# A change to a kernel

A Trainium2 kernel in Tile for eight cores. Each change is traced through the code before it is run; then its result is given, and at the end why.

## The inputs

From the reference program:

~~~python
kernel_name = 'mk_prb_d1_jaxref_r2_9d93a5'
~~~

The reference program's inputs, by name, type and shape, before any split over the cores:

~~~text
L0_attn_x: bfloat16 [2, 4096, 512]
L0_attn_A_ssm: bfloat16 [512, 16]
L0_attn_B_ssm: bfloat16 [512, 16]
L0_attn_C_ssm: bfloat16 [512, 16]
L0_attn_D_ssm: bfloat16 [512]
L0_attn_scale1: bfloat16 [512]
L0_attn_scale2: bfloat16 [512]
L0_attn_w1: bfloat16 [512, 2048]
L0_attn_b1: bfloat16 [2048]
L0_attn_w2: bfloat16 [2048, 512]
L0_attn_b2: bfloat16 [512]
L0_ffn_w_gate: bfloat16 [1408, 512]
L0_ffn_w_up: bfloat16 [1408, 512]
L0_ffn_w_down: bfloat16 [512, 1408]
~~~

## The kernel

This version passes the check below.

~~~python
import ml_dtypes
import numpy as np
import concourse.bass as bass
from concourse import mybir
from concourse.libnrt import (
    PhysicalAddress,
    get_dma_mask_from_physical,
    logical_to_physical_core_id,
)
BF = mybir.dt.bfloat16
F32 = mybir.dt.float32
U16 = mybir.dt.uint16
ALU = mybir.AluOpType
AF = mybir.ActivationFunctionType
AX = mybir.AxisListType.X
ET = mybir.EngineType
ALL = [list(range(8))]
def input_shard_spec():
    all8 = ("core_a", "core_b", "hbm")
    return {
        "L0_attn_x": ("core_a", ("core_b", "hbm"), None),
        "L0_attn_A_ssm": (all8, None),
        "L0_attn_B_ssm": (all8, None),
        "L0_attn_C_ssm": (all8, None),
        "L0_attn_D_ssm": (all8,),
        "L0_attn_scale1": (all8,),
        "L0_ffn_w_gate": ("core_a", ("core_b", "hbm")),
        "L0_ffn_w_up": ("core_a", ("core_b", "hbm")),
        "L0_ffn_w_down": (all8, None),
    }
def _consts():
    eye = np.eye(128, dtype=np.float32)
    mats = np.zeros((128, 128 + 128 + 8 + 512), np.float32)
    mats[:, 0:128] = eye
    mats[:, 128:256] = eye[::-1]
    for p in range(128):
        mats[p, 256 + p // 16] = 1.0
        for m in range(8):
            mats[p, 264 + m * 64:264 + (m + 1) * 64] = 1.0 if m == p // 16 else 0.0
    f = np.zeros((128, 20 + 128 + 129 + 128), np.float32)
    f[:, 0] = -np.arange(128)
    f[:, 2:4] = -1.0 / 512
    f[:, 4:6] = 1.0 / 512
    f[:, 6:8] = 1e-5
    f[:, 8:10] = 1e-6
    f[:, 10:14] = -0.5
    f[:, 14] = -1.0
    f[:, 15] = 1.0
    dt = np.exp(np.linspace(np.log(0.001), np.log(0.1), 16)).astype(np.float32)
    f[:, 20:148] = np.tile(dt, 8)[None]
    f[:, 148:277] = -np.arange(129, dtype=np.float32)[None]
    f[:, 277:405] = eye
    return mats.astype(ml_dtypes.bfloat16), f
def kernel(tc, ins, outs):
    nc = tc.nc
    full = lambda t: t[tuple(slice(None) for _ in t.shape)]
    ins = {k: full(v) for k, v in ins.items()}
    outs = [full(o) for o in outs]
    V, S, G, PE = nc.vector, nc.scalar, nc.gpsimd, nc.tensor
    x_d = ins["L0_attn_x"][0]
    out = outs[0].rearrange("b s d -> (b s) d")
    mats_np, f_np = _consts()
    mats_d = nc.inline_tensor(mats_np)
    f_d = nc.inline_tensor(f_np)
    kr_d = nc.dram_tensor("kr_d", [256, 64], BF)
    PIECES = [(c, 0, 512) for c in range(7)] + [(7, 0, 256), (7, 256, 256)]
    lands = [nc.dram_tensor(f"land{i}", [8, 128, n], BF) for i, (_, _, n) in enumerate(PIECES)]
    from contextlib import ExitStack
    with ExitStack() as es:
        P = es.enter_context(tc.sbuf_pool(name="main", bufs=1))
        ps = es.enter_context(tc.psum_pool(name="ps", bufs=1))
        es.enter_context(tc.manual_schedule(engines={ET.PE, ET.DVE, ET.Activation, ET.Pool, ET.SP}))
        def psum(tag, shape, dt=F32):
            bufs = {"gu": 4, "tp": 2, "mm": 2}[tag]
            return ps.tile(shape, dt, tag=tag, name=tag, bufs=bufs)
        def T(shape, dt=BF, name=None, tag=None, bufs=1):
            return P.tile(shape, dt, name=name, tag=tag or name, bufs=bufs)
        TT, TS = V.tensor_tensor, V.tensor_scalar
        GT = G.tensor_tensor
        act = S.activation
        NB = (24, 20)
        wraw = T([128, 11, 128], name="wraw", tag="w1")
        def load_w(n0, n1, engs):
            for a, k in enumerate(("w_gate", "w_up")):
                engs[a].dma_start(out=wraw[a * 64:(a + 1) * 64, n0:n1], in_=ins[f"L0_ffn_{k}"].rearrange("(n p) h -> p n h", p=64)[:, n0:n1])
        load_w(0, 6, (nc.sync, nc.scalar))
        xs = T([128, 8, 512], name="xs")
        xv = x_d.rearrange("(c p) d -> p c d", p=128)
        cm = T([128, mats_np.shape[1]], name="cm")
        cf = T([128, f_np.shape[1]], F32, name="cf")
        nc.sync.dma_start(out=xs[:, 0:2], in_=xv[:, 0:2])
        nc.sync.dma_start(out=cf[:], in_=f_d[:, :])
        load_w(6, 11, (nc.sync, nc.sync))
        nc.sync.dma_start(out=cm[:], in_=mats_d[:, :])
        nc.sync.dma_start(out=xs[:, 2:4], in_=xv[:, 2:4])
        nc.sync.dma_start(out=xs[:, 4:8], in_=xv[:, 4:8])
        ident, flip, mask8 = cm[:, 0:128], cm[:, 128:256], cm[:, 256:264]
        maskx = cm[:, 264:776]
        negj = cf[:, 0:1]
        cneg, c512, ceps, ceps6, chalf = (cf[:, 2 * i:2 * i + 2] for i in range(1, 6))
        cm1, c1 = cf[:, 14:15], cf[:, 15:16]
        dtr = cf[:, 20:148]
        iota, idf = cf[:, 148:277], cf[:, 277:405]
        abc = T([8, 3, 128], name="abc")
        for i, k in enumerate("ABC"):
            G.dma_start(out=abc[:, i], in_=ins[f"L0_attn_{k}_ssm"].rearrange("(g m) n -> g (m n)", m=8))
        s1g = T([8, 8], name="s1g")
        G.dma_start(out=s1g[:], in_=ins["L0_attn_scale1"].rearrange("(g m) -> g m", m=8))
        ds = T([1, 2, 64], name="ds")
        G.dma_start(out=ds[:, 0], in_=ins["L0_attn_D_ssm"].unsqueeze(0))
        G.dma_start(out=ds[:, 1], in_=ins["L0_attn_scale1"].unsqueeze(0))
        wgu_t = T([128, 11264], name="wgu", tag="wgu")
        wgu = [wgu_t[:, 0:8 * 768].rearrange("p (r f) -> p r f", r=8), wgu_t[:, 8 * 768:11264].rearrange("p (r f) -> p r f", r=8)]
        ur = T([128, 8, 512], name="ur", tag="ur")
        ucols = ur[:].rearrange("p r (c m) -> p m (r c)", m=64)
        yr = T([128, 8, 512], name="yr")
        x1v = lambda c: yr[:, :, c * 64:(c + 1) * 64]
        wd = T([128, 8, 704], name="wd")
        xnp = T([128, 8, 4, 16, 8], name="xnp")
        xqT = T([128, 4, 1024], name="xqT")
        us = T([128, 8, 8, 64], name="us", tag="us")
        vp = T([128, 8, 8, 128], name="vp", tag="big1")
        D0 = T([128, 8, 2, 32], F32, name="D0", tag="hT7")
        kr = T([128, 2, 64], name="kr")
        si = T([128, 8, 2, 32], name="si")
        def scales(amax, np_, n, tag, bufs=1):
            s = T([128, n], name=f"s_{tag}", bufs=bufs)
            r = T([128, n], name=f"r_{tag}", bufs=bufs)
            TS(s[0:np_], amax, 1.0 / 6.0, 1e-12, op0=ALU.mult, op1=ALU.max)
            yield
            with nc.allow_low_precision("block scale reciprocal"):
                V.reciprocal(r[0:np_], s[0:np_])
                yield
            return s, r
        def scales_to(s, r, amax):
            TS(s, amax, 1.0 / 6.0, 1e-12, op0=ALU.mult, op1=ALU.max)
            yield
            with nc.allow_low_precision("block scale reciprocal"):
                V.reciprocal(r, s)
                yield
        def round4(xr, m):
            TS(m.bitcast(U16), xr.bitcast(U16), 0x7FFF, None, op0=ALU.bitwise_and)
            yield
            TS(m, m, 64.0, 96.0, op0=ALU.mult, op1=ALU.max)
            yield
            TT(xr, xr, m, op=ALU.add)
            yield
            TT(xr, xr, m, op=ALU.subtract)
            yield
        def gather(i, dst, src):
            inc = cc.remote_dma_broadcast_einops(dst, src, remote_sem=cc.sems[i], repeat="R p f -> S p R f")
            cc.wait_inc(cc.sems[i], inc, acquire=[dst])
        def exchange(i, dst, src):
            inc = cc.remote_dma_broadcast_einops(dst, src, remote_sem=cc.sems[i], rearrange="R p S f -> S p R f")
            cc.wait_inc(cc.sems[i], inc, acquire=[dst])
        def run(*gens):
            live, vals = list(enumerate(gens)), [None] * len(gens)
            while live:
                nxt = []
                for i, g in live:
                    try:
                        next(g)
                        nxt.append((i, g))
                    except StopIteration as e:
                        vals[i] = e.value
                live = nxt
            return vals[0] if len(vals) == 1 else vals
        def w_quant(u, eng):
            c = NB[u] // 4
            raw = wraw[:, 6 * u:6 * u + c].rearrange("p n (b j) -> p (n b) j", j=16)
            wam = T([128, 48], F32, name="wam", bufs=2)
            V.tensor_reduce(wam[:, 0:8 * c], raw, axis=AX, op=ALU.max, apply_absolute_value=True)
            yield
            s, r = yield from scales(wam[:, 0:8 * c], 128, 8 * c, f"w{u}")
            e = c * 128
            wx = T([128, 768], name="wx", tag="sc0", bufs=2)
            wm = T([128, 768], name="wm", tag="sc1", bufs=2)
            wq = T([128, 768], name="wq", tag="sc2", bufs=2)
            TT(wx[:, 0:e].rearrange("p (b j) -> p b j", j=16), raw, r[:].unsqueeze(2).broadcast_to([128, 8 * c, 16]), op=ALU.mult)
            yield
            yield from round4(wx[:, 0:e], wm[:, 0:e])
            eng.tensor_tensor(wq[:, 0:e].rearrange("p (c j b) -> p c b j", b=8, j=16), wx[:, 0:e].rearrange("p (c b j) -> p c b j", b=8, j=16), s[:].rearrange("p (c b) -> p c b", b=8).unsqueeze(3).broadcast_to([128, c, 8, 16]), op=ALU.mult)
            yield
            return wq
        def w_send(u, wq, xr=None):
            c = NB[u] // 4
            wT = T([128, 2, 16, NB[u]], name="wT", tag=("hT3", "hT2")[u])
            tp = psum("tp", [128, c, 2, 64], BF)
            for n in range(c):
                PE.transpose(tp[:, n].rearrange("p a q -> p (a q)"), wq[:, n * 128:(n + 1) * 128], ident)
            if xr:
                x_tr(xr)
            for a in range(2):
                S.copy(wT[:, a].rearrange("p j (n b) -> p n b j", b=4), tp[:, :, a].rearrange("p n (b j) -> p n b j", b=4))
            gather(u, wgu[u], wT[:].rearrange("p a j b -> p (a j b)"))
        nm = T([128, 8], F32, name="nm")
        vs = T([128, 8], F32, name="vs")
        rstd = T([128, 8], F32, name="rstd")
        kk = T([128, 8], F32, name="kk")
        nb = T([128, 8], F32, name="nb")
        def ln_sum(g, ks=(0, 1)):
            for c in (2 * g + k for k in ks):
                junk = T([128, 512], name="junk", bufs=1)
                act(junk[:], xs[:, c], AF.Identity, scale=-1.0 / 512, accum_out=nm[:, c:c + 1])
        def ln_sq(g):
            for c in (2 * g, 2 * g + 1):
                junk = T([128, 512], name="junk", bufs=1)
                act(junk[:], xs[:, c], AF.Square, bias=nm[:, c:c + 1], accum_out=vs[:, c:c + 1])
            q = slice(2 * g, 2 * g + 2)
            GT(vs[:, q], vs[:, q], c512, op=ALU.mult)
            GT(rstd[:, q], vs[:, q], ceps, op=ALU.add)
            GT(rstd[:, q], rstd[:, q], chalf, op=ALU.pow)
            GT(nb[:, q], nm[:, q], rstd[:, q], op=ALU.mult)
        fks = {}
        def ln_k(g):
            q = slice(2 * g, 2 * g + 2)
            GT(kk[:, q], rstd[:, q], rstd[:, q], op=ALU.mult)
            GT(kk[:, q], kk[:, q], vs[:, q], op=ALU.mult)
            GT(kk[:, q], kk[:, q], ceps6, op=ALU.add)
            GT(kk[:, q], kk[:, q], chalf, op=ALU.pow)
            for c in (2 * g, 2 * g + 1):
                fks[c] = T([128, 128], name="fk", bufs=4)
                GT(fks[c][:], flip, kk[:, c:c + 1].broadcast_to([128, 128]), op=ALU.mult)
        def ln_xn(g, ks=(0, 1)):
            for c in (2 * g + k for k in ks):
                act(xnp[:, c], xs[:, c].rearrange("p (k b j) -> p k j b", b=8, j=16), AF.Identity, bias=nb[:, c:c + 1], scale=rstd[:, c:c + 1])
        xn_nat = lambda c: xnp[:, c].rearrange("p k j b -> p k b j")
        def flips(g, ks=(0, 1)):
            for c in (2 * g + k for k in ks):
                fp = psum("mm", [128, 512])
                PE.matmul(fp[:], fks[c][:], xnp[:, c].rearrange("p k j b -> p (k j b)"), start=True, stop=True)
                S.copy(us[:, :, c, :].rearrange("p (k s) (b j) -> p k s b j", s=2, j=16), fp[:].rearrange("p (k j s b) -> p k s b j", k=4, j=16, s=2))
        def x_quant(c, n):
            cs = slice(c, c + n)
            xam = T([128, 64], F32, name="xam", bufs=2)
            s, r = T([128, 64], name="s_x", bufs=2), T([128, 64], name="r_x", bufs=2)
            m = n * 32
            V.tensor_reduce(xam[:, 0:m].rearrange("p (k b) -> p k b", b=8), xnp[:, cs].rearrange("p c k j b -> p (c k) b j"), axis=AX, op=ALU.max, apply_absolute_value=True)
            yield
            yield from scales_to(s[:, 0:m], r[:, 0:m], xam[:, 0:m])
            xr = T([128, 1024], name="xr", tag="sc0", bufs=2)
            xm = T([128, 1024], name="xm", tag="sc1", bufs=2)
            e = n * 512
            xrv = xr[:, 0:e].rearrange("p (k j b) -> p k j b", j=16, b=8)
            bc = lambda t: t[:, 0:m].rearrange("p (k b) -> p k b", b=8).unsqueeze(2).broadcast_to([128, n * 4, 16, 8])
            TT(xrv, xnp[:, cs].rearrange("p c k j b -> p (c k) j b"), bc(r), op=ALU.mult)
            yield
            yield from round4(xr[:, 0:e], xm[:, 0:e])
            TT(xrv, xrv, bc(s), op=ALU.mult)
            yield
            return c, n, xr
        def x_tr(cnx):
            c, n, xr = cnx
            tp = psum("tp", [128, n, 4, 128], BF)
            for i in range(4 * n):
                PE.transpose(tp[:, i // 4, i % 4], xr[:, i * 128:(i + 1) * 128], ident)
            S.copy(xqT[:, :, c * 128:(c + n) * 128].rearrange("p k (c t) -> p c k t", c=n), tp[:])
        ea = T([8, 128], F32, name="ea", tag="o", bufs=2)
        ac = T([8, 2, 128], F32, name="ac")
        om = T([8, 128], F32, name="om")
        rea = T([8, 128], F32, name="rea", tag="o", bufs=2)
        arow = T([128, 2, 8], F32, name="arow")
        dA128 = T([128, 8], F32, name="dA128")
        mc = T([128, 8, 8], name="mc")
        dsum = T([1, 64], name="dsum")
        ek = T([128, 8, 130], name="ek", tag="hT5")
        toep = T([128, 128, 64], name="toep", tag="big0")
        def par_a():
            act(ea[:], abc[:, 0], AF.Exp)
            act(rea[:], abc[:, 0], AF.Exp, scale=-1.0)
            GT(ac[:, 0], ea[:], dtr[0:8], op=ALU.mult)
        def par_a2():
            act(om[:], ac[:, 0], AF.Exp, scale=-1.0)
            GT(rea[:], rea[:], abc[:, 1], op=ALU.mult)
            GT(rea[:], rea[:], abc[:, 2], op=ALU.mult)
            GT(rea[:].rearrange("g (m n) -> g m n", n=16), rea[:].rearrange("g (m n) -> g m n", n=16), s1g[:].unsqueeze(2).broadcast_to([8, 8, 16]), op=ALU.mult)
            GT(om[:], om[:], rea[:], op=ALU.mult)
        def par_a3():
            GT(ac[:, 1], rea[:], om[:], op=ALU.subtract)
            GT(dsum[:], ds[:, 0], ds[:, 1], op=ALU.mult)
        def par_b():
            arow_p = psum("mm", [128, 2, 8])
            for i in range(2):
                PE.transpose(arow_p[:, i], ac[:, i], idf[0:8, 0:8])
            S.copy(arow[:], arow_p[:])
            act(dA128[:], arow[:, 0], AF.Exp, scale=-128.0)
        def par_p():
            prod = T([128, 8, 129], F32, name="prod", tag="big0")
            GT(prod[:], iota.unsqueeze(1).broadcast_to([128, 8, 129]), arow[:, 0].unsqueeze(2).broadcast_to([128, 8, 129]), op=ALU.mult)
            GT(mc[:], mask8.unsqueeze(1).broadcast_to([128, 8, 8]), arow[:, 1].unsqueeze(2).broadcast_to([128, 8, 8]), op=ALU.mult)
            return prod
        def par_e(prod):
            act(ek[:, :, 0:129], prod[:], AF.Exp)
        def par_k():
            kp = psum("mm", [128, 64])
            for g in range(8):
                PE.matmul(kp[:, 8 * g:8 * g + 8], ek[:, g, 0:128], mc[:, g], start=(g == 0), stop=False)
            PE.matmul(kp[:], ident[0:1, :], dsum[:], start=False, stop=True)
            S.copy(kr[:, 0], kp[:])
            S.dma_start(out=kr_d[127:255, :], in_=kr[:, 0])
        def par_t():
            S.dma_start(out=toep[:].rearrange("p i m -> p (i m)"), in_=bass.AP(kr_d[:, :].tensor, 0, [[64, 128], [1, 8192]]))
        def par_c():
            vt = psum("tp", [128, 8, 128], BF)
            for g in range(8):
                PE.transpose(vt[:, g], ek[:, g, 0:128], ident)
            vpa = vp[:]
            vdiag = bass.AP(vpa.tensor, vpa.offset, [list(vpa.ap[0]), [1024, 8], [144, 8], [1, 16]])
            S.copy(vdiag, vt[:].rearrange("p g (m n) -> p g m n", n=16))
            G.tensor_copy(D0[:, :, :, 1:32], dA128[:].unsqueeze(2).unsqueeze(3).broadcast_to([128, 8, 2, 31]))
        so = T([128, 512], F32, name="so", tag="hT6")
        sm = T([128, 8, 8, 64], name="sm", tag="big1")
        def states():
            zp = psum("mm", [128, 8, 64])
            for g in range(8):
                for m in range(8):
                    PE.matmul(zp[:, g], vp[:, g, m], ucols[:, 8 * g + m], start=(g == 0 and m == 0), stop=(g == 7 and m == 7))
            V.tensor_tensor_scan(so[:], D0[:].rearrange("p a b c -> p (a b c)"), zp[:].rearrange("p a b -> p (a b)"), 0.0, op0=ALU.mult, op1=ALU.add)
            sov = so[:].rearrange("p (g b c) -> p g b c", g=8, b=2)
            for b in range(2):
                TT(si[:, :, b, 1:32], sov[:, :, b, 0:31], arow[:, 1].unsqueeze(2).broadcast_to([128, 8, 31]), op=ALU.mult)
            for g in range(8):
                TT(sm[:, g], si[:, g].rearrange("p b c -> p (b c)").unsqueeze(1).broadcast_to([128, 8, 64]), maskx.rearrange("p (m c) -> p m c", m=8), op=ALU.mult)
        def apply(ys, gs):
            ysv = ys[:].rearrange("p s c m -> p m (s c)")
            for g in gs:
                yp = psum(("mm", "gu")[g % 2], [128, 8, 64])
                for m in range(8):
                    PE.matmul(yp[:, m], toep[:, :, 8 * g + m], ucols[:, 8 * g + m], start=(m == 0), stop=False)
                PE.matmul(yp[:].rearrange("p m c -> p (m c)"), ek[:, g, 1:129], sm[:, g].rearrange("p m c -> p (m c)"), start=False, stop=True)
                S.copy(ysv[:, 8 * g:8 * g + 8], yp[:])
        def wd_quant():
            raw = wdraw[:].rearrange("p (b j) -> p b j", j=16)
            dam = T([128, 44], F32, name="dam")
            V.tensor_reduce(dam[:], raw, axis=AX, op=ALU.max, apply_absolute_value=True)
            yield
            s, r = yield from scales(dam[:], 128, 44, "d")
            dx = T([128, 704], name="dx", tag="sc0", bufs=2)
            dm = T([128, 704], name="dm", tag="sc1", bufs=2)
            dh = T([128, 704], name="dq", tag="sc2", bufs=2)
            TT(dx[:].rearrange("p (b j) -> p b j", j=16), raw, r[:].unsqueeze(2).broadcast_to([128, 44, 16]), op=ALU.mult)
            yield
            yield from round4(dx[:], dm[:])
            TT(dh[:].rearrange("p (j b) -> p b j", j=16), dx[:].rearrange("p (b j) -> p b j", j=16), s[:].unsqueeze(2).broadcast_to([128, 44, 16]), op=ALU.mult)
            yield
            return dh
        def wd_send(dq):
            wdT = T([128, 11, 64], name="wdT", tag="hT1")
            tp = psum("tp", [128, 11, 64], BF)
            for i in range(5):
                PE.transpose(tp[:, 2 * i:2 * i + 2].rearrange("p h r -> p (h r)"), dq[:, i * 128:(i + 1) * 128], ident)
            for h in range(2):
                hp = slice(64 * h, 64 * h + 64)
                PE.transpose(tp[hp, 10], dq[hp, 640:704], ident[hp, hp])
            S.copy(wdT[:], tp[:])
            gather(4, wd[:], wdT[:].rearrange("p a b -> p (a b)"))
        hs, hTs = {}, {}
        def gate_up(c, u, eng, *fill):
            if c not in hs:
                hs[c] = T([128, 1408], name="h", bufs=7)
            h = hs[c]
            for half in range(2):
                n = NB[u] * 16
                gp = psum("gu", [128, n])
                up = psum("gu", [128, n])
                for a, pt in enumerate((gp, up)):
                    for k in range(4):
                        PE.matmul(pt[:], xqT[:, k, c * 128:(c + 1) * 128], wgu[u][:, half * 4 + k, a * n:(a + 1) * n], start=(k == 0), stop=(k == 3))
                sg = T([128, 384], name="sg", bufs=5)
                act(sg[:, 0:n], gp[:], AF.Silu)
                ub = T([128, 384], name="ub", bufs=5)
                S.copy(ub[:, 0:n], up[:])
                hb = h[:].rearrange("p (f j b) -> p f j b", f=2, j=16)[:, half, :, 24 * u:24 * u + NB[u]]
                jb = lambda t: t[:, 0:n].rearrange("p (j b) -> p j b", j=16)
                eng.tensor_tensor(hb, jb(sg), jb(ub), op=ALU.mult)
                if half < len(fill) and fill[half]:
                    fill[half]()
        def h_quant(c, eng=None):
            h = hs[c]
            hm = T([128, 1408], name="hm", tag="sc1", bufs=2)
            am = T([128, 88], F32, name="am", bufs=2)
            V.tensor_reduce(am[:], h[:].rearrange("p (q j b) -> p q b j", q=2, j=16), axis=AX, op=ALU.max, apply_absolute_value=True)
            yield
            s, r = yield from scales(am[:], 128, 88, "h", bufs=2)
            hv = h[:].rearrange("p (q j b) -> p q j b", q=2, j=16)
            bc = lambda t: t[:].rearrange("p (q b) -> p q b", q=2).unsqueeze(2).broadcast_to([128, 2, 16, 44])
            TT(hv, hv, bc(r), op=ALU.mult)
            yield
            yield from round4(h[:], hm[:])
            (eng or G).tensor_tensor(hv, hv, bc(s), op=ALU.mult)
            yield
        def h_tr(c):
            h = hs[c]
            hT = hTs[c] = T([128, 11, 128], name=f"hT{c}")
            for lo, n in ((0, 6), (6, 5)):
                tp = psum("tp", [128, n, 128], BF)
                for i in range(n):
                    q, f = (lo + i) // 2, (lo + i) % 2
                    if lo + i < 10:
                        PE.transpose(tp[:, i], h[:, f * 704 + q * 128:f * 704 + q * 128 + 128], ident)
                    else:
                        for f in range(2):
                            PE.transpose(tp[64 * f:64 * f + 64, i], h[:, f * 704 + 640:f * 704 + 704], ident)
                S.copy(hT[:, lo:lo + n], tp[:])
        ss = T([128, 8], F32, name="ss")
        r2 = T([128, 8], F32, name="r2")
        def a_x1(hf):
            for c in range(4 * hf, 4 * hf + 4):
                yv = x1v(c).rearrange("p (k r) (b j) -> p k r b j", r=2, j=16)
                TT(yv, xnp[:, c].rearrange("p k j (r b) -> p k r b j", r=2), yv, op=ALU.add)
        def a_sq(c):
            junk = T([128, 512], name="junk")
            act(junk[:].rearrange("p (r m) -> p r m", r=8), x1v(c), AF.Square, accum_out=ss[:, c:c + 1])
        def a_r2(hf):
            sl = slice(4 * hf, 4 * hf + 4)
            GT(r2[:, sl], ss[:, sl], cf[:, 4:5].broadcast_to([128, 4]), op=ALU.mult)
            GT(r2[:, sl], r2[:, sl], cf[:, 8:9].broadcast_to([128, 4]), op=ALU.add)
            GT(r2[:, sl], r2[:, sl], cf[:, 10:14], op=ALU.pow)
        def a_h2(hf):
            h2s = []
            for c in range(4 * hf, 4 * hf + 4):
                h2 = T([128, 512], name="h2", tag=("sc0", "sc2")[c % 2], bufs=2)
                h2s.append(h2)
                TS(h2[:].rearrange("p (r m) -> p r m", r=8), x1v(c), r2[:, c:c + 1], None, op0=ALU.mult)
            return h2s
        def a_tr(hf, h2s, ks=range(4)):
            for k in ks:
                tp = psum("tp", [128, 4, 128], BF)
                for i in range(4):
                    PE.transpose(tp[:, i], h2s[i][:, k * 128:(k + 1) * 128], ident)
                act(h2T[:, k, hf * 512:(hf + 1) * 512], tp[:].rearrange("p i t -> p (i t)"), AF.Copy, scale=bs[:, 16 + k:17 + k])
        def a_res(c):
            rv = res[:, c].rearrange("p (r m) -> p r m", r=8)
            GT(res[:, c], xs[:, c], b2b[:], op=ALU.add)
            GT(rv, rv, x1v(c), op=ALU.add)
        gTs = {}
        def mm1(hf, fs):
            for f in fs:
                pt = psum("gu", [128, 512])
                for k in range(4):
                    PE.matmul(pt[:], w1[:, k, f * 128:(f + 1) * 128], h2T[:, k, hf * 512:(hf + 1) * 512], start=(k == 0), stop=(k == 3))
                act(gTs[hf][:, f], pt[:], AF.Gelu, bias=bs[:, f:f + 1])
        def outp(c, piece, lo, n):
            cs = slice(lo, lo + n)
            pt = psum("mm", [128, n])
            for f in range(16):
                PE.matmul(pt[:], gTs[c // 4][:, f, (c % 4) * 128:(c % 4 + 1) * 128], w2[:, f, cs], start=(f == 0), stop=False)
            for i in range(11):
                PE.matmul(pt[:], hTs[c][:, i], wd[:].rearrange("p r (i m) -> p i r m", m=64)[:, i, lo // 64:(lo + n) // 64], start=False, stop=(i == 10))
            o = T([128, n], name="o", bufs=2)
            TT(o[:], pt[:], res[:, c, cs], op=ALU.add)
            for arm in tc.SwitchCoreId([ET.Pool, ET.SP], n=128):
                rank = arm.logical % 8
                node = arm.node_id_4 & 1
                phys = lambda k: logical_to_physical_core_id(arm.logical - rank + k, node, trn_type="TRN2")
                if rank:
                    root = phys(0)
                    pa = PhysicalAddress.from_phys(root)
                    cc.remote_dma(lands[piece][rank, :, :], o[:], remote_sem=cc.sems[5 + piece], pid=pa.pnc, routing_id=pa.rid, dma_engine_mask=get_dma_mask_from_physical(arm.pa.phys, root))
                else:
                    if piece == 0:
                        cc.wait_entry_barrier(synchronizes=[l[:, :, :] for l in lands])
                    tot = sum(bin(get_dma_mask_from_physical(phys(k), arm.pa.phys)).count("1") for k in range(1, 8))
                    cc.wait_inc(cc.sems[5 + piece], tot, acquire=[lands[piece][:, :, :]])
                    nc.sync.dma_start(out=out[c * 128:(c + 1) * 128, cs], in_=o[:])
                    if n == 512:
                        ov = out.rearrange("(r c q p) d -> c q r (p d)", r=8, c=8, q=16)[c]
                        lv = lands[piece][1:8, :, :].rearrange("r (q p) d -> q r (p d)", q=16)
                    else:
                        ov = out[:, cs].rearrange("(r c p) d -> c p r d", r=8, c=8)[c]
                        lv = lands[piece][1:8, :, :].rearrange("r p d -> p r d")
                    nc.sync.dma_start(out=ov[:, 1:8], in_=lv)
        cc = es.enter_context(tc.collective(replica_groups=ALL, shared_outs=[wgu[0], wgu[1], ur[:], yr[:], wd[:], *[l[:, :, :] for l in lands]], sems=14))
        vpz = vp[:].rearrange("p a b c -> p (a b c)").bitcast(mybir.dt.uint32)
        def warm(n):
            for _ in range(n):
                pt = psum("mm", [128, 512])
                PE.matmul(pt[:], ident, xs[:, 0], start=True, stop=True)
        G.memset(kr[:, 1], 0.0)
        nc.sync.dma_start(out=kr_d[0:127, :], in_=kr[0:127, 1])
        wdraw = T([128, 704], name="wdraw", tag="hT4")
        for h in range(2):
            nc.sync.dma_start(out=wdraw[64 * h:64 * h + 64, :], in_=ins["L0_ffn_w_down"][:, 704 * h:704 * h + 704])
        par_a()
        ln_sum(0)
        par_a2()
        ln_sq(0)
        ln_sum(1)
        wq0 = run(w_quant(0, V))
        ln_xn(0)
        par_a3()
        par_b()
        w_send(0, wq0)
        prod = par_p()
        ln_sq(1)
        ln_sum(2, (0,))
        par_e(prod)
        act(T([1, 1], name="one")[:], negj[0:1], AF.Silu)
        G.memset(D0[:], 0.0)
        G.memset(si[:], 0.0)
        G.memset(vpz, 0)
        ln_xn(1, (0,))
        warm(15)
        wq1, xr = run(w_quant(1, V), x_quant(0, 1))
        ln_sum(2, (1,))
        w_send(1, wq1, xr)
        ln_xn(1, (1,))
        xr1 = run(x_quant(1, 1))
        xr23 = run(x_quant(2, 2))
        gate_up(0, 0, G, lambda: x_tr(xr1), lambda: ln_sq(2))
        ln_k(0)
        par_k()
        gate_up(1, 0, G, lambda: ln_xn(2, (0,)), lambda: ln_xn(2, (1,)))
        flips(0)
        gate_up(0, 1, G, lambda: ln_sum(3, (0,)), lambda: ln_sum(3, (1,)))
        par_t()
        gate_up(1, 1, G, None, lambda: ln_sq(3))
        x_tr(xr23)
        xr45 = run(x_quant(4, 2))
        gate_up(2, 0, G, None, lambda: ln_xn(3, (0,)))
        ln_k(1)
        gate_up(2, 1, G, lambda: ln_xn(3, (1,)))
        flips(1)
        ln_k(2)
        xr67 = run(x_quant(6, 2))
        gate_up(3, 0, G, lambda: flips(2, (0,)))
        ln_k(3)
        flips(2, (1,))
        x_tr(xr45)
        gate_up(3, 1, G, lambda: flips(3, (0,)), lambda: flips(3, (1,)))
        exchange(2, ur[:], us[:].rearrange("p s c m -> p s (c m)"))
        run(h_quant(0, G))
        par_c()
        dq = run(wd_quant())
        vec20 = T([20, 128], name="vec20")
        S.dma_start(out=vec20[0:16, :], in_=ins["L0_attn_b1"].rearrange("(f p) -> f p", p=128))
        S.dma_start(out=vec20[16:20, :], in_=ins["L0_attn_scale2"].rearrange("(f p) -> f p", p=128))
        b2b = T([128, 512], name="b2b")
        S.dma_start(out=b2b[:], in_=ins["L0_attn_b2"].unsqueeze(0).broadcast_to([128, 512]))
        bs = T([128, 20], F32, name="bs")
        gate_up(4, 0, G)
        x_tr(xr67)
        states()
        h_tr(0)
        w1 = T([128, 4, 2048], name="w1")
        S.dma_start(out=w1[:], in_=ins["L0_attn_w1"].rearrange("(k p) f -> p k f", p=128))
        gate_up(4, 1, G)
        ys = T([128, 8, 8, 64], name="ys", tag="us")
        apply(ys, range(8))
        exchange(3, yr[:], ys[:].rearrange("p s c m -> p s (c m)"))
        wd_send(dq)
        vp20 = psum("tp", [128, 20], BF)
        PE.transpose(vp20[:], vec20[:], ident[0:20, 0:20])
        S.copy(bs[:], vp20[:])
        run(h_quant(1, V))
        gate_up(5, 0, G)
        gate_up(5, 1, G)
        a_x1(0)
        h2T = T([128, 4, 1024], name="h2T", tag="ur")
        res = xs
        gate_up(6, 0, G, lambda: a_sq(0), lambda: a_sq(1))
        a_x1(1)
        h_tr(1)
        gate_up(6, 1, G, lambda: a_sq(2), lambda: a_sq(3))
        a_r2(0)
        h2s = a_h2(0)
        gate_up(7, 0, G, lambda: a_sq(4), lambda: a_sq(5))
        a_tr(0, h2s)
        gate_up(7, 1, G, lambda: a_sq(6), lambda: a_sq(7))
        a_r2(1)
        run(h_quant(2, V))
        w2 = T([128, 16, 512], name="w2", tag="wgu")
        nc.sync.dma_start(out=w2[:], in_=ins["L0_attn_w2"].rearrange("(f p) d -> p f d", p=128))
        gTs[0] = T([128, 16, 512], name="gT0", tag="big0")
        gTs[1] = T([128, 16, 512], name="gT1", tag="big1")
        mm1(0, range(6))
        h_tr(2)
        run(h_quant(3))
        h2s = a_h2(1)
        a_res(0)
        mm1(0, range(6, 10))
        a_tr(1, h2s, (0, 1))
        mm1(0, range(10, 13))
        a_tr(1, h2s, (2, 3))
        mm1(0, range(13, 16))
        h_tr(3)
        run(h_quant(4))
        a_res(1)
        mm1(1, range(0, 6))
        h_tr(4)
        run(h_quant(5))
        a_res(2)
        mm1(1, range(6, 13))
        h_tr(5)
        run(h_quant(6))
        a_res(3)
        mm1(1, range(13, 16))
        run(h_quant(7))
        for i, p in enumerate(PIECES):
            if i == 0:
                for c in range(4, 8):
                    a_res(c)
            outp(p[0], i, p[1], p[2])
            if i < 2:
                h_tr(6 + i)
~~~

## The check

Each version is built for the chip and then run in the instruction-level simulator with its race detector on. The run must end, and the outputs must be finite and agree with the reference within bounds. A version can fail by a data race, a semaphore race, a deadlock, NaN or inf, wrong values, a read of memory that it has not written, or a refusal by the build. The simulator fills memory that was never written with NaN and refuses most reads of bytes that still belong to an earlier tile. Tile gives a tile its slot at its first write; tiles of one tag take their slots in the order in which the code first writes them, while other ready work may be reordered; a deadlock over slots is found when the kernel is built. The race detector takes semaphore waits and drains, with what follows from them, as order. Queue order serves between TensorE's matmuls and transposes, except in the row-tile case below; on another engine it does not order a compute instruction's write after an earlier compute instruction's read, whatever the distance. It also counts as data races, when nothing orders them, two engines on one PSUM bank and 32-partition quadrant, reads included; two matmuls from different row tiles of one tiling mode into one bank and quadrant; and two Pool instructions in which different Q7 cores both read or both write the same 16 partitions, the cores being counted from each operand's start partition. A wait on an engine's compute instruction covers its earlier compute instructions. Most reads of SBUF or PSUM bytes last written under another tensor's name are refused, padding included.

## Change 1, to the kernel above

~~~diff
--- before.py
+++ after.py
@@ -202,10 +202,12 @@
             for c in (2 * g + k for k in ks):
                 junk = T([128, 512], name="junk", bufs=1)
                 act(junk[:], xs[:, c], AF.Identity, scale=-1.0 / 512, accum_out=nm[:, c:c + 1])
-        def ln_sq(g):
-            for c in (2 * g, 2 * g + 1):
+        def ln_sq(g, ks=(0, 1)):
+            for c in (2 * g + k for k in ks):
                 junk = T([128, 512], name="junk", bufs=1)
                 act(junk[:], xs[:, c], AF.Square, bias=nm[:, c:c + 1], accum_out=vs[:, c:c + 1])
+            if 1 not in ks:
+                return
             q = slice(2 * g, 2 * g + 2)
             GT(vs[:, q], vs[:, q], c512, op=ALU.mult)
             GT(rstd[:, q], vs[:, q], ceps, op=ALU.add)
@@ -225,11 +227,11 @@
             for c in (2 * g + k for k in ks):
                 act(xnp[:, c], xs[:, c].rearrange("p (k b j) -> p k j b", b=8, j=16), AF.Identity, bias=nb[:, c:c + 1], scale=rstd[:, c:c + 1])
         xn_nat = lambda c: xnp[:, c].rearrange("p k j b -> p k b j")
-        def flips(g, ks=(0, 1)):
+        def flips(g, ks=(0, 1), copy=S.copy):
             for c in (2 * g + k for k in ks):
                 fp = psum("mm", [128, 512])
                 PE.matmul(fp[:], fks[c][:], xnp[:, c].rearrange("p k j b -> p (k j b)"), start=True, stop=True)
-                S.copy(us[:, :, c, :].rearrange("p (k s) (b j) -> p k s b j", s=2, j=16), fp[:].rearrange("p (k j s b) -> p k s b j", k=4, j=16, s=2))
+                copy(us[:, :, c, :].rearrange("p (k s) (b j) -> p k s b j", s=2, j=16), fp[:].rearrange("p (k j s b) -> p k s b j", k=4, j=16, s=2))
         def x_quant(c, n):
             cs = slice(c, c + n)
             xam = T([128, 64], F32, name="xam", bufs=2)
@@ -507,31 +509,31 @@
         ln_xn(1, (1,))
         xr1 = run(x_quant(1, 1))
         xr23 = run(x_quant(2, 2))
+        dq = run(wd_quant())
+        xr45 = run(x_quant(4, 2))
+        vcopy = V.tensor_copy
+        ln_k(0)
         gate_up(0, 0, G, lambda: x_tr(xr1), lambda: ln_sq(2))
-        ln_k(0)
         par_k()
-        gate_up(1, 0, G, lambda: ln_xn(2, (0,)), lambda: ln_xn(2, (1,)))
-        flips(0)
-        gate_up(0, 1, G, lambda: ln_sum(3, (0,)), lambda: ln_sum(3, (1,)))
+        gate_up(1, 0, G, lambda: flips(0, (0,)), lambda: flips(0, (1,)))
         par_t()
-        gate_up(1, 1, G, None, lambda: ln_sq(3))
-        x_tr(xr23)
-        xr45 = run(x_quant(4, 2))
-        gate_up(2, 0, G, None, lambda: ln_xn(3, (0,)))
         ln_k(1)
-        gate_up(2, 1, G, lambda: ln_xn(3, (1,)))
-        flips(1)
+        gate_up(0, 1, G, lambda: ln_xn(2, (0,)), lambda: ln_xn(2, (1,)))
+        gate_up(1, 1, G, lambda: x_tr(xr23), lambda: ln_sum(3, (0,)))
         ln_k(2)
+        gate_up(2, 0, G, lambda: ln_sum(3, (1,)), lambda: ln_sq(3, (0,)))
+        gate_up(2, 1, G, lambda: ln_sq(3, (1,)), lambda: flips(1, (0,)))
+        flips(1, (1,), vcopy)
+        ln_k(3)
+        gate_up(3, 0, G, lambda: flips(2, (0,)), lambda: ln_xn(3, (0,)))
+        flips(2, (1,), vcopy)
+        gate_up(3, 1, G, lambda: ln_xn(3, (1,)), lambda: x_tr(xr45))
+        flips(3, (0,))
+        flips(3, (1,), vcopy)
         xr67 = run(x_quant(6, 2))
-        gate_up(3, 0, G, lambda: flips(2, (0,)))
-        ln_k(3)
-        flips(2, (1,))
-        x_tr(xr45)
-        gate_up(3, 1, G, lambda: flips(3, (0,)), lambda: flips(3, (1,)))
         exchange(2, ur[:], us[:].rearrange("p s c m -> p s (c m)"))
         run(h_quant(0, G))
         par_c()
-        dq = run(wd_quant())
         vec20 = T([20, 128], name="vec20")
         S.dma_start(out=vec20[0:16, :], in_=ins["L0_attn_b1"].rearrange("(f p) -> f p", p=128))
         S.dma_start(out=vec20[16:20, :], in_=ins["L0_attn_scale2"].rearrange("(f p) -> f p", p=128))
~~~

### Trace

1. Hunks in order.
   - `ln_sq(g, ks=(0, 1))`: loops over a subset of chunks and returns before the Pool chain when `1 not in ks`. Touches `junk`, `vs`, `rstd`, `nb`.
   - `flips(..., copy=S.copy)`: the evacuation of the "mm" PSUM tile into `us` may run on another engine.
   - Main sequence: `dq = run(wd_quant())` and `xr45 = run(x_quant(4, 2))` move before `gate_up(0, 0, ...)`. `vcopy = V.tensor_copy` is added and `ln_k(0)` moves up.
   - Fills of `gate_up` for chunks 0 to 3 are redistributed: `x_tr`, `ln_xn`, `ln_sum`, `ln_sq`, `flips`. `ln_k(1..3)` and `par_t` move with them. `xr67` stays before the exchange.
   - The old `dq = run(wd_quant())` after `par_c()` goes. Tags touched include sc0, sc1, sc2, fk, tp, mm, gu.

2. `ln_sq` split. Group 3 runs as `ln_sq(3, (0,))` and then `ln_sq(3, (1,))`. The first call writes `vs[:, 6:7]` and returns. The second writes `vs[:, 7:8]` and runs the Pool chain on `q = 6:8`. Both columns are written before `GT(vs[:, q], ...)`. Their `nm` columns come from `ln_sum(3, (0,))` in `gate_up(1, 1)` and `ln_sum(3, (1,))` in the first fill of `gate_up(2, 0)`, whose second fill is the first `ln_sq(3)`. `ln_k(3)` follows both. This closes.

3. `flips` with `vcopy`. Is the operand legal? VectorE reads the fp32 PSUM tile `fp` and writes bf16 `us` in SBUF, with one tensor input. The PSUM page of the Trainium skill lets VectorE read PSUM at any dtype. Each "mm" tile has its own bank; the matmul precedes the copy by data dependence, and the slot's next tile waits for release. No collision arises.

4. fk slots, bufs=4. `ln_k(0)` takes fk 0 and 1, `ln_k(1)` takes 2 and 3. `ln_k(2)` takes 4 and 5 over 0 and 1, whose readers `flips(0, (0,))` and `flips(0, (1,))` stand earlier, in `gate_up(1, 0)`. `ln_k(3)` takes 6 and 7 over 2 and 3; `flips(1, (0,))` and `flips(1, (1,), vcopy)` precede it. This closes.

5. sc0 slots, bufs=2. Write order is wx for u=0, wx for u=1, xr (chunk 0), xr1, xr23, dx, xr45, xr67. dx reuses the slot of xr1, whose last reader is `x_tr(xr1)` in the first fill of `gate_up(0, 0)`, later in the code. Can PE reach it while VectorE waits? PE first runs the chunk-0 matmuls of half 0, which need `xqT` chunk 0 (from `x_tr(xr)` inside `w_send(1, ...)`) and two of four "gu" tiles. Neither needs VectorE after dx. dx then gets its slot.

6. xr45 can take the slot that dx leaves, since VectorE alone uses dx; xr23 keeps its own until its reader `x_tr(xr23)` in the first fill of `gate_up(1, 1)`. A cycle needs a check, because the multiply into xr45 reads `xnp[:, 4:6]` and `ln_xn(2, (0,))`, later in the code, writes those bytes. ScalarE therefore stalls at `ln_xn(2, (0,))` after half 0 of `gate_up(0, 1)` until that multiply is done.
   PE continues: half 1 of `gate_up(0, 1)` takes the other two "gu" tiles, and half 0 of `gate_up(1, 1)` takes the two that half 0 of `gate_up(0, 1)` freed, since Silu and copy precede the fill. The tp tile for `x_tr(xr23)` takes the slot of an earlier one, already evacuated. The transposes run and free the slot of xr23; VectorE, with the slot of dx, does not wait for them. No cycle shows.

7. sc1 and sc2. The `dm` and xm tiles are used by VectorE alone. `dq` takes the sc2 slot of the first wq, whose transposes in `w_send(0, wq0)` are done. It is held until `wd_send(dq)`, and `a_h2` follows that. `wdraw` is loaded by DMA before `par_a()`, so the moved `wd_quant` reads written data.

8. Step 6 raises the question of data: who writes `xnp[:, 4:6]` before `run(x_quant(4, 2))`? With c=4 and n=2, the first instruction is `V.tensor_reduce(xam[:, 0:m]..., xnp[:, cs]...)` with `cs = slice(4, 6)` and m=64.
   - `xnp` is written only by `ln_xn`, as `xnp[:, c]` for c in 2g+k.
   - Calls before the moved line: `ln_xn(0)` writes chunks 0 and 1, `ln_xn(1, (0,))` chunk 2, `ln_xn(1, (1,))` chunk 3.
   - `ln_xn(2, (0,))` and `ln_xn(2, (1,))`, which write chunks 4 and 5, are now fills of `gate_up(0, 1)`, after it.
   - Even `ln_sq(2)`, which makes `rstd` and `nb` for group 2, is a fill of `gate_up(0, 0)`, also later.
   In the earlier version `ln_xn(2, ...)` ran in `gate_up(1, 0)`, ahead of `run(x_quant(4, 2))`; the change reversed them.

9. Can the dependence tracking put it right? A read traced before a write gives only write-after-read order: `ln_xn(2)` is held behind the reduce and the multiply, as in step 6. So the reduce sees chunks 4 and 5 before any write, on every schedule. `xnp` has its own tag with bufs=1, so those bytes belong to no earlier tile; they are simply never written and hold NaN.

10. Remaining places. `x_quant(6, 2)` follows `ln_xn(3, (0,))` and `ln_xn(3, (1,))`, so chunks 6 and 7 are written. `gate_up(2, 0)` and `gate_up(3, 0)` follow `x_tr(xr23)`. `flips(2, ...)` follows `ln_xn(2)` and `ln_k(2)`. `par_t` still follows the store in `par_k`. `x_tr(xr45)` precedes `gate_up(4, 0)`, but it would carry the bad data into `xqT`.

11. Weighing. Slots, PSUM and the split helpers close. The one certain fault is the read of `xnp[:, 4:6]` before its only writers. It is met at the first `tensor_reduce` of `x_quant(4, 2)`, before any value could reach an output. The bytes are NaN fill, so a NaN report is the near alternative, but the first event is the read of unwritten memory. The forecast is failure by that read.

Verdict before the run: it reads memory that it has not written, or goes out of bounds (chance of passing: 3 in 100).

### Result

The version read memory that it had not written, or went out of bounds.

~~~text
concourse.bass_interp.WorkerFailure: Worker process crashed during simulation: 1 (exit code 1), 3 (exit code 1), 4 (exit code 1), 5 (exit code 1), 6 (exit code 1), 7 (exit code 1), 8 (exit code 1)
Worker 1 raised RuntimeError: Attempt to read data for sbuf tensor xnp_130 (id: 17) accessed memory that's uninitialized
(The other workers' errors are in this exception's `raised`, and on stderr.)
~~~

## Trying a fix

Steps 8 and 9 found it: the message's `xnp_130` (id: 17), reported uninitialized by worker 1, is `xnp`, whose chunks 4 and 5 `x_quant(4, 2)` reads too early. After `gate_up(1, 1, ...)` both those chunks and the `sc0` slot freed by `x_tr(xr23)` are in code order.

~~~diff
--- before.py
+++ after.py
@@ -511,5 +511,4 @@
         xr23 = run(x_quant(2, 2))
         dq = run(wd_quant())
-        xr45 = run(x_quant(4, 2))
         vcopy = V.tensor_copy
         ln_k(0)
@@ -521,4 +520,5 @@
         gate_up(0, 1, G, lambda: ln_xn(2, (0,)), lambda: ln_xn(2, (1,)))
         gate_up(1, 1, G, lambda: x_tr(xr23), lambda: ln_sum(3, (0,)))
+        xr45 = run(x_quant(4, 2))
         ln_k(2)
         gate_up(2, 0, G, lambda: ln_sum(3, (1,)), lambda: ln_sq(3, (0,)))
~~~

Both `ln_xn(2, ...)` fills now precede `x_quant(4, 2)`, so every byte it reads is written. `xr45` takes the slot that dx has left, and `x_tr(xr45)` still follows. VectorE reaches the three `vcopy` evacuations after that quantization, which waits on none of them. No tile is added. The remaining risk is a fault hidden behind the early stop, in the split `ln_sq` or the moved `dq`; neither shows one. Chance of passing: 90 in 100.

The patched version passed the check.

The run confirms that the unwritten read is gone and that no further fault shows under the check; the patched version was not run on a chip. The patch cures the fault. It gives up only the early place of `xr45`, which the code rules out; the rest of the change stays. By the code, any place after `ln_xn(2, (1,))` and before `x_tr(xr45)` supplies the written chunks.

## Why change 1 failed

The deciding rule, that a read like that of this `tensor_reduce` needs an earlier write, comes from the check and the message. Before the change, both `ln_xn(2, ...)` calls stood in `gate_up(1, 0, ...)`, ahead of `run(x_quant(4, 2))`. A chip would be harmed too: by the code, the `xqT` columns of chunks 4 and 5 would be made from leftover SBUF bytes (not run).

The trace in hindsight. The forecast was right. Step 8 decided it, by listing every `ln_xn` call ahead of the moved read, and step 9 closed the escape by dependence tracking. The worry over a cycle on the slots of sc0 (steps 5 and 6) is settled as well: a deadlock over slots is found when the kernel is built, and the failing version was built and reached the simulation. The patched version places `xr45` after both `ln_xn(2, ...)` fills, so the stall of ScalarE in step 6 is gone. The wait of step 5, for `x_tr(xr1)`, remains, and the version passed with it.

To carry over. When a change hoists a stage that reads slices of a tile, list the writers of those slices in code order, including writers passed as fill callbacks, and confirm that every one whose data the stage needs stands before the new place.
